# A change to a kernel

A Trainium2 kernel in Tile. Each change is traced through the code before it is run; then its result is given, and at the end why.

## The reference

~~~python
import numpy as np
import jax
import jax.numpy as jnp
def _softmax(x, axis=-1):
    return jax.nn.softmax(x, axis=axis)
def _gelu(x):
    return jax.nn.gelu(x, approximate=True)
def _silu(x):
    return jax.nn.silu(x)
def _sigmoid(x):
    return jax.nn.sigmoid(x)
def _layernorm(x, axis=-1, eps=1e-05):
    m = jnp.mean(x, axis=axis, keepdims=True)
    v = jnp.var(x, axis=axis, keepdims=True)
    return (x - m) / jnp.sqrt(v + eps)
def _scatter_add(tgt, idx, src, axis=0):
    return tgt.at[idx].add(src)
def _segment_sum(src, seg, n):
    return jax.ops.segment_sum(src, seg, n)
kernel_name = 'mk_sandwich_d1_jaxref_r8_c21502'
def setup_inputs(seed: int=0):
    np.random.seed(seed)
    _w = jnp.asarray
    def _L0_attn_setup():
        import jax, jax.numpy as jnp
        import numpy as np
        Q_DIM = 512
        N_HEADS = 32
        HEAD_DIM = 128
        INNER = N_HEADS * HEAD_DIM
        EPS = 1e-06
        def rms_norm(x, w):
            xf = x.astype(jnp.float32)
            var = jnp.mean(xf * xf, axis=-1, keepdims=True)
            return (w.astype(jnp.float32) * xf * jax.lax.rsqrt(var + EPS)).astype(x.dtype)
        key = jax.random.key(seed)
        ks = jax.random.split(key, 12)
        s = 1.0 / np.sqrt(Q_DIM)
        return {'hidden_states': jax.random.normal(ks[0], (2, 256, Q_DIM), dtype=jnp.float32), 'Wq': jax.random.normal(ks[1], (Q_DIM, INNER), dtype=jnp.float32) * s, 'bq': jnp.zeros((INNER,), dtype=jnp.float32), 'Wk': jax.random.normal(ks[2], (Q_DIM, INNER), dtype=jnp.float32) * s, 'bk': jnp.zeros((INNER,), dtype=jnp.float32), 'Wv': jax.random.normal(ks[3], (Q_DIM, INNER), dtype=jnp.float32) * s, 'bv': jnp.zeros((INNER,), dtype=jnp.float32), 'Wo': jax.random.normal(ks[4], (INNER, Q_DIM), dtype=jnp.float32) * s, 'bo': jnp.zeros((Q_DIM,), dtype=jnp.float32), 'gq': jnp.ones((INNER,), dtype=jnp.float32), 'gk': jnp.ones((INNER,), dtype=jnp.float32)}
    _L0_attn_in = _L0_attn_setup()
    def _L0_ffn_setup():
        import jax, jax.numpy as jnp
        import numpy as np
        MAX_THRESHOLD = 1.0 / 8.0
        SCALING = 32.0 / 16.0
        key = jax.random.key(seed)
        ks = jax.random.split(key, 8)
        B_, S, D, O, E, R = (4, 256, 512, 512, 8, 16)
        sd = 1.0 / np.sqrt(D)
        return {'x': jax.random.normal(ks[0], (B_, S, D), jnp.float32), 'W_base': jax.random.normal(ks[1], (O, D), jnp.float32) * sd, 'b_base': jax.random.normal(ks[2], (O,), jnp.float32) * 0.01, 'W_gate': jax.random.normal(ks[3], (E, D), jnp.float32) * sd, 'W_thr': jax.random.normal(ks[4], (1, D), jnp.float32) * sd, 'b_thr': jax.random.normal(ks[5], (1,), jnp.float32) * 0.01, 'A': jax.random.normal(ks[6], (E, R, D), jnp.float32) * sd, 'B': jax.random.normal(ks[7], (O,), jnp.float32)[None, :, None] * jnp.zeros((E, O, R), jnp.float32) + jax.random.normal(jax.random.fold_in(key, 7), (E, O, R), jnp.float32) * (1.0 / np.sqrt(R))}
    _L0_ffn_in = _L0_ffn_setup()
    _d = {'L0_attn_hidden_states': _L0_attn_in['hidden_states'], 'L0_attn_Wq': _L0_attn_in['Wq'], 'L0_attn_bq': _L0_attn_in['bq'], 'L0_attn_Wk': _L0_attn_in['Wk'], 'L0_attn_bk': _L0_attn_in['bk'], 'L0_attn_Wv': _L0_attn_in['Wv'], 'L0_attn_bv': _L0_attn_in['bv'], 'L0_attn_Wo': _L0_attn_in['Wo'], 'L0_attn_bo': _L0_attn_in['bo'], 'L0_attn_gq': _L0_attn_in['gq'], 'L0_attn_gk': _L0_attn_in['gk'], 'L0_ffn_W_base': _L0_ffn_in['W_base'], 'L0_ffn_b_base': _L0_ffn_in['b_base'], 'L0_ffn_W_gate': _L0_ffn_in['W_gate'], 'L0_ffn_W_thr': _L0_ffn_in['W_thr'], 'L0_ffn_b_thr': _L0_ffn_in['b_thr'], 'L0_ffn_A': _L0_ffn_in['A'], 'L0_ffn_B': _L0_ffn_in['B']}
    _x0 = _d['L0_attn_hidden_states']
    _d['L0_attn_hidden_states'] = jax.random.normal(jax.random.fold_in(jax.random.key(seed), 1), (2, 512, 512), dtype=_x0.dtype)
    del _x0
    return _d
def reference(L0_attn_hidden_states, L0_attn_Wq, L0_attn_bq, L0_attn_Wk, L0_attn_bk, L0_attn_Wv, L0_attn_bv, L0_attn_Wo, L0_attn_bo, L0_attn_gq, L0_attn_gk, L0_ffn_W_base, L0_ffn_b_base, L0_ffn_W_gate, L0_ffn_W_thr, L0_ffn_b_thr, L0_ffn_A, L0_ffn_B):
    def _L0_attn_ref(hidden_states, Wq, bq, Wk, bk, Wv, bv, Wo, bo, gq, gk):
        import jax, jax.numpy as jnp
        import numpy as np
        Q_DIM = 512
        N_HEADS = 32
        HEAD_DIM = 128
        INNER = N_HEADS * HEAD_DIM
        EPS = 1e-06
        def rms_norm(x, w):
            xf = x.astype(jnp.float32)
            var = jnp.mean(xf * xf, axis=-1, keepdims=True)
            return (w.astype(jnp.float32) * xf * jax.lax.rsqrt(var + EPS)).astype(x.dtype)
        B, S, _ = hidden_states.shape
        q = hidden_states @ Wq + bq
        k = hidden_states @ Wk + bk
        v = hidden_states @ Wv + bv
        q = rms_norm(q, gq)
        k = rms_norm(k, gk)
        q = q.reshape(B, S, N_HEADS, HEAD_DIM).transpose(0, 2, 1, 3)
        k = k.reshape(B, S, N_HEADS, HEAD_DIM).transpose(0, 2, 1, 3)
        v = v.reshape(B, S, N_HEADS, HEAD_DIM).transpose(0, 2, 1, 3)
        scale = 1.0 / np.sqrt(HEAD_DIM)
        attn = jnp.einsum('bhqd,bhkd->bhqk', q.astype(jnp.float32), k.astype(jnp.float32)) * scale
        attn = jax.nn.softmax(attn, axis=-1)
        out = jnp.einsum('bhqk,bhkd->bhqd', attn, v.astype(jnp.float32))
        out = out.transpose(0, 2, 1, 3).reshape(B, S, INNER).astype(hidden_states.dtype)
        return out @ Wo + bo
    def _L0_ffn_ref(x, W_base, b_base, W_gate, W_thr, b_thr, A, B):
        import jax, jax.numpy as jnp
        import numpy as np
        MAX_THRESHOLD = 1.0 / 8.0
        SCALING = 32.0 / 16.0
        base = jnp.einsum('bsd,od->bso', x, W_base) + b_base
        D = x.shape[-1]
        xf = x.reshape(-1, D)
        gate_logits = jax.nn.softmax(xf @ W_gate.T, axis=-1)
        thresholds = jax.nn.sigmoid(xf @ W_thr.T + b_thr) * MAX_THRESHOLD
        adapted = gate_logits - thresholds
        selected = (adapted >= 0).astype(x.dtype)
        weights = adapted * selected
        wsum = jnp.sum(weights, axis=-1, keepdims=True)
        wsum = jnp.where(wsum == 0, jnp.ones_like(wsum), wsum)
        weights = weights / wsum
        h = jnp.einsum('nd,erd->ner', xf, A)
        moe = jnp.einsum('ner,ne,eor->no', h, weights, B) * SCALING
        out = base + moe.reshape(base.shape)
        return out
    x = L0_attn_hidden_states
    x = x + _layernorm(_L0_attn_ref(_layernorm(x, axis=-1), L0_attn_Wq, L0_attn_bq, L0_attn_Wk, L0_attn_bk, L0_attn_Wv, L0_attn_bv, L0_attn_Wo, L0_attn_bo, L0_attn_gq, L0_attn_gk), axis=-1)
    x = x + _layernorm(_L0_ffn_ref(_layernorm(x, axis=-1), L0_ffn_W_base, L0_ffn_b_base, L0_ffn_W_gate, L0_ffn_W_thr, L0_ffn_b_thr, L0_ffn_A, L0_ffn_B), axis=-1)
    return x
_drawn_inputs = setup_inputs
def setup_inputs(seed=0):
    import zlib
    import numpy as np
    out = dict(_drawn_inputs(seed))
    spreads = {'L0_attn_bq': (0.0, 0.1),
     'L0_attn_bk': (0.0, 0.8),
     'L0_attn_bv': (0.0, 0.1),
     'L0_attn_bo': (0.0, 0.1),
     'L0_attn_gq': (1.0, 0.2),
     'L0_attn_gk': (1.0, 0.2)}
    factors = {'L0_ffn_b_base': 8.0}
    for name, (base, spread) in spreads.items():
        noise = np.random.default_rng([zlib.crc32(name.encode()), seed]).standard_normal(out[name].shape)
        drawn = base * np.exp(spread * noise) if base else spread * noise
        out[name] = jnp.asarray(drawn.astype(out[name].dtype))
    for name, factor in factors.items():
        out[name] = (out[name] * factor).astype(out[name].dtype)
    return out
~~~

## The kernel

This version passes the check below. Parts that the changes do not touch are left out, as marked.

~~~python
from contextlib import ExitStack
import concourse.bass as bass
import concourse.tile as tile
from concourse import mybir
from concourse.bass import ts
from concourse.bass_isa import ReduceOp
from concourse.masks import make_identity
from concourse._compat import with_exitstack
F32 = mybir.dt.float32
AF = mybir.ActivationFunctionType
ALU = mybir.AluOpType
AX = mybir.AxisListType
P = 128
S = 512
D = 512
H = 32
INNER = H * P
NT = S // P
NK = D // P
GH = 4
E, R = 8, 16
ET = mybir.EngineType
IN_ORDER = {ET.PE, ET.DVE, ET.Activation, ET.Pool}
LN_EPS = 1e-5
RMS_EPS = 1e-6
@with_exitstack
def kernel_body(ctx: ExitStack, tc: tile.TileContext, x, wq, wk, wv, wo, vecs, rows, wbase, gates, bexp, out):
    nc = tc.nc
    B = x.shape[0]
    N = H * B
# ... lines 31 to 43 stand in the diff
    def tt(name):
        return tmp.tile([P, 512], F32, tag="tmp", name=name)
    def wide(name):
        return spool.tile([P, NT, 512], F32, tag="wide", name=name)
    turn_of = [0]
    def pt(name, tag=None):
        if tag is None:
            tag = ("ps", "aux")[turn_of[0] % 2]
            turn_of[0] += 1
        return psum.tile([P, 512], F32, tag=tag, name=name)
    def load_x(b, t, name):
        xt = xpool.tile([P, D], F32, tag="x", name=f"{name}{b}_{t}")
        nc.sync.dma_start(out=xt, in_=x[b, ts(t, P), :])
        return xt
    def load_w(src, name):
        w = wpool.tile([P, 4, 512], F32, tag="w", name=name)
        nc.sync.dma_start(out=w, in_=src.rearrange("(c p) f -> p c f", p=P))
        return w
    xs = [[load_x(b, t, "x") for t in range(NT)] for b in range(B)]
    wq0 = load_w(wq[:, ts(0, GH * P)], "w_q0")
    ident = const.tile([P, P], F32, tag="ident", name="ident")
    make_identity(nc, ident)
    ones = const.tile([P, P], F32, tag="ones", name="ones")
    nc.gpsimd.memset(ones, 1.0)
    epst = const.tile([P, 3], F32, tag="epst", name="epst")
    nc.gpsimd.memset(epst[:, 0:1], LN_EPS)
    nc.gpsimd.memset(epst[:, 1:2], RMS_EPS)
    nc.gpsimd.memset(epst[:, 2:3], P * RMS_EPS)
    vec = const.tile([P, 5, H], F32, tag="vec", name="vec")
    nc.sync.dma_start(out=vec, in_=vecs)
    bq, bk, bv = (vec[:, i, :] for i in range(3))
    row = const.tile([P, 2 * D + 1], F32, tag="row", name="row")
    nc.sync.dma_start(out=row, in_=rows.partition_broadcast(P))
    bo_b, bbase_b, bthr = row[:, 0:D], row[:, D : 2 * D], row[:, 2 * D : 2 * D + 1]
    nbthr = const.tile([P, 1], F32, tag="nbthr", name="nbthr")
    def norms(srcs, name):
        waiting = []
        def ready():
            i, mv, rs = waiting.pop(0)
            nc.vector.reciprocal(rs, rs)
            shift = small.tile([P, 1], F32, tag="shift", name=f"shift_{name}_{i}")
            nc.vector.scalar_tensor_tensor(shift, mv[:, 0:1], -1.0, rs, ALU.mult, ALU.mult)
            return i, rs, shift
        for i, src in enumerate(srcs):
            st = small.tile([P, 6], F32, tag="st", name=f"st_{name}_{i}")
            mv = small.tile([P, 2], F32, tag="mv", name=f"mv_{name}_{i}")
            nc.vector.bn_stats(st, src)
            nc.vector.bn_aggr(mv, st)
            rs = small.tile([P, 1], F32, tag="rs", name=f"rs_{name}_{i}")
            nc.scalar.activation(rs, mv[:, 1:2], AF.Sqrt, bias=epst[:, 0:1], scale=1.0)
            waiting.append((i, mv, rs))
            if i > 0:
                yield ready()
        yield ready()
    def norm_transposed(tiles, name, tag):
        n = wide(f"n_{name}")
        pss = [pt(f"nt_{name}_{c}", tag) for c in range(NK)]
        for i, rs, shift in norms(tiles, name):
            nc.scalar.activation(n[:, i, :], tiles[i], AF.Identity, bias=shift, scale=rs)
            for c in range(NK):
                nc.tensor.transpose(pss[c][:, ts(i, P)], n[:, i, ts(c, P)], ident)
        outs = []
        for c in range(NK):
            o = npool.tile([P, 512], F32, tag="nT", name=f"nT_{name}_{c}")
            if c % 2 == 0:
                nc.vector.tensor_copy(o, pss[c])
            else:
                nc.scalar.copy(o, pss[c])
            outs.append(o)
        return outs
    def token_sums(xTs):
        (b11, b21), (b12, b22) = ((xT[0:2], xT[2:4]) for xT in xTs)
        t1, t2, t3, t4 = (
            [xpool.tile([P, 512], F32, tag="x", name=f"t{i + 1}_{c}") for c in range(2)] for i in range(4)
        )
        for c in range(2):
            nc.vector.tensor_tensor(t1[c], b12[c], b11[c], ALU.subtract)
            nc.vector.tensor_tensor(t2[c], b22[c], t1[c], ALU.subtract)
            nc.vector.tensor_tensor(t3[c], b22[c], b12[c], ALU.subtract)
            nc.vector.tensor_tensor(t4[c], b21[c], t2[c], ALU.subtract)
        return [t1, t2, t3, t4]
    def weight_sums(w, name):
        a11, a12, a21, a22 = w[:, 0:2, 0:256], w[:, 2:4, 0:256], w[:, 0:2, 256:512], w[:, 2:4, 256:512]
        out = [vpool.tile([P, 2, 256], F32, tag="v", name=f"s{i + 1}_{name}") for i in range(4)]
        s1, s2, s3, s4 = out
        nc.gpsimd.tensor_tensor(s1, a21, a22, ALU.add)
        nc.gpsimd.tensor_tensor(s2, s1, a11, ALU.subtract)
# ... lines 131 to 137 stand in the diff
        for g in range(G):
            a11, a12, a22, s1, s2, s3, s4 = parts
            if g + 1 < G:
                w = load_w(w_src[:, ts(g + 1, GH * P)], f"w_{name}{g + 1}")
                parts = weight_sums(w, f"{name}{g + 1}")
            def product(i, a, x, j):
                ps = pt(f"p{i}_{name}{g}_{j}")
                for c in range(2):
                    nc.tensor.matmul(ps, a[:, c, ts(j, P)], x[c], start=(c == 0), stop=(c == 1))
                return ps
            def column(v, j):
                return v[:, g * GH + j : g * GH + j + 1]
            def tile_of(what, j):
                return opool.tile([P, 512], F32, tag="o", name=f"{what}_{name}{g}_{j}")
            def head(b, j):
                return pool.tile([P, 512], F32, tag=name, name=f"{name}{b}_{g * GH + j}")
            def keep_it(o, b, j):
                h = g * GH + j
                if b not in begun:
                    begun.add(b)
                    nc.scalar.activation(accs[b], o, AF.Square)
                else:
# ... lines 160 to 167 stand in the diff
            for j in two:
                ps = product(1, a11, xTs[0][0:2], j)
                nc.scalar.activation(u1[j], ps, AF.Identity, bias=column(bias, j), scale=1.0)
            for j in two:
                ps = product(2, a12, xTs[0][2:4], j)
                o = head(0, j)
                nc.vector.tensor_tensor(o, ps, u1[j], ALU.add)
                keep_it(o, 0, j)
            if len(xTs) < B:
# ... lines 177 to 201 stand in the diff
                nc.vector.tensor_tensor(o, ps, u2[j], ALU.add)
                keep_it(o, 1, j)
            yield g
    def attention():
        xTs = [norm_transposed(xs[0], "a0", "aux")]
        nc.vector.tensor_scalar(nbthr, bthr, -1.0, None, ALU.mult)
        gqk = const.tile([P, H], F32, tag="gqk", name="gqk")
        nc.vector.tensor_tensor(gqk, vec[:, 3, :], vec[:, 4, :], ALU.mult)
        same = const.tile([P, 4, 32], F32, tag="same", name="same")
        for i in range(4):
# ... lines 212 to 238 stand in the diff
                nc.tensor.matmul(ssk[:, t : t + 1], acck[b][:, ts(t, P)], ones[:, 0:1], start=True, stop=True)
            nc.scalar.activation(rks[b], ssk[:, 0:NT], AF.Sqrt, bias=epst[:, 2:3], scale=float(P) / INNER)
            nc.vector.reciprocal(rks[b], rks[b])
        vs, wos = {}, {}
# ... lines 243 to 310 stand in the diff
                nc.sync.dma_start(out=v, in_=keptv[b, g, t])
                vs[b, g, t] = v
        qs, kk = {}, {}
        def fetch(i):
            h, b = divmod(i, B)
# ... lines 316 to 326 stand in the diff
            s = wide(f"s{b}_{h}")
            for k in range(NT):
# ... lines 329 to 347 stand in the diff
            nc.vector.transpose(dT, d)
            part = small.tile([P, 16], F32, tag="part", name=f"part{i}")
            nc.vector.tensor_reduce(part, dT.rearrange("p (j r) -> p j r", r=32), AX.X, ALU.add)
            return part
        def reciprocals(i, part):
            psd = pt(f"psd{i}", "ps")
            nc.tensor.matmul(psd[:, 0:16], same.rearrange("p i c -> p (i c)"), part, start=True, stop=True)
            inv = small.tile([P, 16], F32, tag="inv", name=f"inv{i}")
            nc.vector.reciprocal(inv, psd[:, 0:16])
            r = tt(f"r{i}")
            nc.vector.transpose(
                r.rearrange("p (j c) -> p j c", c=32), inv.unsqueeze(2).to_broadcast([P, 16, 32])
            )
            return r
        def below_top(i):
            s, top = ss[i], ms[i]
            nc.vector.tensor_tensor(s, s, top.unsqueeze(1).to_broadcast([P, NT, 512]), ALU.subtract)
        def exponentials(i):
            nc.scalar.activation(ss[i], ss[i], AF.Exp)
        os = {}
        def weighted(i):
            h, b = divmod(i, B)
            g, j = divmod(h, GH)
            po = pt(f"o{b}_{h}", "aux")
            for k in range(NT):
                nc.tensor.matmul(po, vs[b, g, k][:, ts(j, P)], ss[i][:, k, :], start=(k == 0), stop=(k == NT - 1))
            return po
        def divided(i, po, r):
            h, b = divmod(i, B)
            o = opool.tile([P, 512], F32, tag="o", name=f"oh{b}_{h}")
# ... lines 378 to 384 stand in the diff
            for j in range(GH):
# ... lines 386 to 409 stand in the diff
                fetch(i + 3)
            if n == 2:
# ... lines 412 to 441 stand in the diff
        for add in adds:
            add()
        adds = [outward(NG - 1, NT + n, "aux") for n in range(NT)]
        for b in range(B):
            x2 = ys[b * NT : (b + 1) * NT]
            for _ in residual(again[b], x2, f"r{b}"):
                pass
            if b == 0:
                first = ffn(0, x2, wb, gate_sb, bexp_sb)
                next(first)
                for add in adds:
                    add()
                next(first)
            else:
                second = ffn(1, x2, wb, gate_sb, bexp_sb)
                for part in (second, first, first, second, second):
                    next(part)
                for _ in first:
                    pass
                for _ in second:
                    pass
    def residual(xts, ys, name):
        waiting = []
        def add():
            i, rs = waiting.pop(0)
            nc.vector.scalar_tensor_tensor(ys[i], ys[i], rs, xts[i], ALU.mult, ALU.add)
            return i
        for i, rs, shift in norms(ys, name):
            nc.scalar.activation(xts[i], xts[i], AF.Identity, bias=shift, scale=1.0)
            if waiting:
                yield add()
            waiting.append((i, rs))
        yield add()
    def ffn(b, xs, w, gate_sb, bexp_sb):
        xT = norm_transposed(xs, f"f{b}", "ps" if b == 0 else "aux")
        yield
        hs = wide(f"hs{b}")[:, :, 0 : E * R + E + 1]
        for t in range(NT):
            ps = pt(f"hg{b}_{t}", "aux")
            for c in range(NK):
                nc.tensor.matmul(
                    ps[:, 0 : E * R + E + 1], xT[c][:, ts(t, P)], gate_sb[:, c, :], start=(c == 0), stop=(c == NK - 1)
                )
            nc.scalar.copy(hs[:, t, :], ps[:, 0 : E * R + E + 1])
        pss = []
        for t in range(NT):
            ps = pt(f"f{b}_{t}", "ps")
            for c in range(NK):
                nc.tensor.matmul(ps, xT[c][:, ts(t, P)], w[:, c, :], start=(c == 0), stop=False)
            pss.append(ps)
        yield
        def sm(name, n=NT):
            return small.tile([P, n], F32, tag=name, name=f"{name}{b}", bufs=1)
        def per_token(v):
            return v.unsqueeze(2).to_broadcast([P, NT, E])
        gl = hs[:, :, E * R : E * R + E]
        mx = sm("gmx")
        nc.vector.tensor_reduce(mx, gl, AX.X, ALU.max)
        ew = small.tile([P, NT, E], F32, tag="ew", name=f"ew{b}", bufs=1)
        nc.vector.tensor_tensor(ew, gl, per_token(mx), ALU.subtract)
        nc.scalar.activation(ew, ew, AF.Exp)
        thr = sm("thr")
        nc.scalar.activation(thr, hs[:, :, E * R + E], AF.Exp, bias=nbthr, scale=-1.0)
        nc.vector.tensor_scalar(thr, thr, 8.0, 8.0, ALU.mult, ALU.add)
        nc.vector.reciprocal(thr, thr)
        se = sm("gse")
        nc.vector.tensor_reduce(se, ew, AX.X, ALU.add)
        nc.vector.reciprocal(se, se)
        nc.vector.tensor_tensor(ew, ew, per_token(se), ALU.mult)
        nc.vector.tensor_tensor(ew, ew, per_token(thr), ALU.subtract)
        nc.vector.tensor_scalar(ew, ew, 0.0, None, ALU.max)
        ws = sm("gws")
        nc.vector.tensor_reduce(ws, ew, AX.X, ALU.add)
        iz = sm("giz")
        nc.vector.tensor_scalar(iz, ws, 0.0, None, ALU.is_equal)
        nc.vector.tensor_tensor(ws, ws, iz, ALU.add)
        nc.vector.reciprocal(ws, ws)
        nc.vector.tensor_scalar(ws, ws, 2.0, None, ALU.mult)
        nc.vector.tensor_tensor(ew, ew, per_token(ws), ALU.mult)
        pst = pt(f"hT{b}", "aux")
        for t in range(NT):
            hw = tt(f"hw{b}_{t}")
            nc.vector.tensor_tensor(
                hw[:, 0 : E * R].rearrange("p (e r) -> p e r", r=R),
                hs[:, t, 0 : E * R].rearrange("p (e r) -> p e r", r=R),
                ew[:, t, :].unsqueeze(2).to_broadcast([P, E, R]),
                ALU.mult,
            )
            nc.tensor.transpose(pst[:, ts(t, P)], hw[:, 0:P], ident)
        yield
        hT = tt(f"hwT{b}")
        nc.scalar.copy(hT, pst)
        zs = []
        for t in range(NT):
            nc.tensor.matmul(pss[t], hT[:, ts(t, P)], bexp_sb, start=False, stop=True)
            z = vpool.tile([P, 512], F32, tag="v", name=f"z{b}_{t}")
            nc.vector.tensor_tensor(z, pss[t], bbase_b, ALU.add)
            zs.append(z)
        yield
        for t in residual(xs, zs, f"z{b}"):
            nc.sync.dma_start(out=out[b, ts(t, P), :], in_=zs[t])
# ... lines 543 to 548 left out
):
# ... lines 550 to 553 left out
    arrays = {
        "x": L0_attn_hidden_states,
        "wq": L0_attn_Wq,
        "wk": L0_attn_Wk,
        "wv": L0_attn_Wv,
        "wo": L0_attn_Wo,
        "vecs": np.stack([np.asarray(v).reshape(H, P).T for v in head_vectors], axis=1),
        "rows": np.concatenate([np.asarray(v).reshape(-1) for v in (L0_attn_bo, L0_ffn_b_base, L0_ffn_b_thr)]),
        "wbase": np.asarray(L0_ffn_W_base).T,
        "gates": np.concatenate(
            [np.asarray(L0_ffn_A).reshape(E * R, D), np.asarray(L0_ffn_W_gate), np.asarray(L0_ffn_W_thr)], axis=0
        ).T,
        "bexp": np.asarray(L0_ffn_B).transpose(0, 2, 1).reshape(E * R, D),
# ... lines 567 to 570 left out
    args = [nc.dram_tensor(k, v.shape, mybir.dt.from_np(v.dtype), kind="ExternalInput").ap() for k, v in arrays.items()]
    args.append(nc.dram_tensor("out", shape, F32, kind="ExternalOutput").ap())
# ... lines 573 to 576 left out
~~~

## The check

Each version is built for the chip and then run in the instruction-level simulator with its race detector on. The run must end, and the outputs must be finite and agree with the reference within bounds. A version can fail by a data race, a semaphore race, a deadlock, NaN or inf, wrong values, a read of memory that it has not written, or a refusal by the build. The simulator fills memory that was never written with NaN and refuses most reads of bytes that still belong to an earlier tile. Tile gives a tile its slot at its first write; tiles of one tag take their slots in the order in which the code first writes them, while other ready work may be reordered; a deadlock over slots is found when the kernel is built.

## Change 1, to the kernel above

~~~diff
--- before.py
+++ after.py
@@ -31,13 +31,16 @@
     const = ctx.enter_context(tc.tile_pool(name="const", bufs=1))
     xpool = ctx.enter_context(tc.tile_pool(name="xpool", bufs=B * NT))
     npool = ctx.enter_context(tc.tile_pool(name="npool", bufs=B * NK))
-    vpool = ctx.enter_context(tc.tile_pool(name="vpool", bufs=2 * B * NT))
+    ypool = ctx.enter_context(tc.tile_pool(name="ypool", bufs=B * NT))
+    upool = ctx.enter_context(tc.tile_pool(name="upool", bufs=7))
+    vpool = ctx.enter_context(tc.tile_pool(name="vpool", bufs=3 * NT))
     qpool = ctx.enter_context(tc.tile_pool(name="qpool", bufs=5))
     kpool = ctx.enter_context(tc.tile_pool(name="kpool", bufs=5))
-    opool = ctx.enter_context(tc.tile_pool(name="opool", bufs=GH * B + 8))
+    opool = ctx.enter_context(tc.tile_pool(name="opool", bufs=GH * B + 5))
     spool = ctx.enter_context(tc.tile_pool(name="spool", bufs=3))
     tmp = ctx.enter_context(tc.tile_pool(name="tmp", bufs=6))
-    wpool = ctx.enter_context(tc.tile_pool(name="wpool", bufs=4))
+    wpool = ctx.enter_context(tc.tile_pool(name="wpool", bufs=2))
+    hpool = ctx.enter_context(tc.tile_pool(name="hpool", bufs=3))
     small = ctx.enter_context(tc.tile_pool(name="small", bufs=4))
     psum = ctx.enter_context(tc.tile_pool(name="psum", bufs=4, space=bass.MemoryType.PSUM))
     dram = ctx.enter_context(tc.tile_pool(name="dram", bufs=1, space=bass.MemoryType.DRAM))
@@ -131,7 +134,7 @@
         nc.gpsimd.tensor_tensor(s3, a11, a21, ALU.subtract)
         nc.gpsimd.tensor_tensor(s4, a12, s2, ALU.subtract)
         return [a11, a12, a22] + out
-    def project(xTs, sums, w_src, bias, step, name, pool, keep, accs, w, gain=None):
+    def project(xTs, sums, w_src, bias, step, name, pool, keep, accs, w, between=lambda: None):
         G = H // GH
         begun = set()
         parts = weight_sums(w, f"{name}0")
@@ -160,8 +163,6 @@
                     sq = tt(f"sq_{name}{b}_{h}")
                     nc.scalar.activation(sq, o, AF.Square)
                     nc.gpsimd.tensor_tensor(accs[b], accs[b], sq, ALU.add)
-                if gain is not None:
-                    nc.scalar.activation(o, o, AF.Copy, scale=gain[:, h : h + 1])
                 nc.sync.dma_start(out=keep[b, h], in_=o)
             two = range(2)
             u1 = [tile_of("u1", j) for j in two]
@@ -177,25 +178,30 @@
                 xTs.append(norm_transposed(xs[1], "a1", "aux"))
                 sums.extend(token_sums(xTs))
             t1, t2, t3, t4 = sums
+            between()
             u2 = [tile_of("u2", j) for j in two]
             for j in two:
                 ps = product(6, s2, t2, j)
                 nc.vector.tensor_tensor(u2[j], ps, u1[j], ALU.add)
+            between()
             u3 = [tile_of("u3", j) for j in two]
             for j in two:
                 ps = product(7, s3, t3, j)
                 nc.vector.scalar_tensor_tensor(u3[j], ps, column(step, j), u2[j], ALU.add, ALU.add)
+            between()
             for j in two:
                 ps = product(4, a22, t4, j)
                 o = head(0, j + 2)
                 nc.vector.tensor_tensor(o, ps, u3[j], ALU.add)
                 keep_it(o, 0, j + 2)
+            between()
             for j in two:
                 ps = product(5, s1, t1, j)
                 o = head(1, j + 2)
                 nc.vector.tensor_tensor(o, ps, u3[j], ALU.add)
                 nc.vector.tensor_tensor(u2[j], ps, u2[j], ALU.add)
                 keep_it(o, 1, j + 2)
+            between()
             for j in two:
                 ps = product(3, s4, xTs[1][2:4], j)
                 o = head(1, j)
@@ -212,27 +218,56 @@
             rows32 = slice(32 * i, 32 * i + 32)
             for j in range(4):
                 nc.vector.tensor_copy(same[rows32, j, :], ident[rows32, rows32])
-        rqs = [const.tile([P, 512], F32, tag=f"rq{b}", name=f"rq{b}") for b in range(B)]
+        rqs = [ypool.tile([P, 512], F32, tag="y", name=f"rq{b}") for b in range(B)]
         rks = [const.tile([P, NT], F32, tag=f"rk{b}", name=f"rk{b}") for b in range(B)]
         keptq = dram.tile([B, H, P, 512], F32, tag="q", name="keptq")
         keptk = dram.tile([B, H, P, 512], F32, tag="k", name="keptk")
-        accq = [const.tile([P, 512], F32, tag=f"accq{b}", name=f"accq{b}") for b in range(B)]
-        acck = [const.tile([P, 512], F32, tag=f"acck{b}", name=f"acck{b}") for b in range(B)]
+        G = GH * B
+        NG = H // GH
+        accq = [ypool.tile([P, 512], F32, tag="y", name=f"accq{b}") for b in range(B)]
+        acck = [ypool.tile([P, 512], F32, tag="y", name=f"acck{b}") for b in range(B)]
         steps = const.tile([P, 2, H], F32, tag="steps", name="steps")
         for i in range(2):
             of, to = (v.rearrange("p (g j) -> p g j", j=GH) for v in (vec[:, i, :], steps[:, i, :]))
             nc.vector.tensor_tensor(to[:, :, 0:2], of[:, :, 2:4], of[:, :, 0:2], ALU.subtract)
+        keptw = dram.tile([NG // 2, 4, 2, P, 512], F32, tag="w", name="keptw")
+        wvq = wv.rearrange("(k c p) (q f) -> k c p q f", p=P, c=2, f=512)
+        def value_sums(p, c):
+            a11, a12, a21, a22 = ws = [kpool.tile([P, 512], F32, tag="k", name=f"a{i}_v{p}_{c}") for i in range(4)]
+            for w, (q, k) in zip(ws, ((0, 0), (0, 1), (1, 0), (1, 1))):
+                nc.sync.dma_start(out=w, in_=wvq[k, c, :, 2 * p + q, :])
+            s1, s3, s4 = a22, a21, a12
+            s2 = kpool.tile([P, 512], F32, tag="k", name=f"s2_v{p}_{c}")
+            nc.gpsimd.tensor_tensor(s1, a21, a22, ALU.add)
+            nc.gpsimd.tensor_tensor(s2, s1, a11, ALU.subtract)
+            nc.gpsimd.tensor_tensor(s3, a11, a21, ALU.subtract)
+            nc.gpsimd.tensor_tensor(s4, a12, s2, ALU.subtract)
+            for i, w in enumerate((s1, s2, s3, s4)):
+                nc.sync.dma_start(out=keptw[p, i, c], in_=w)
+        keptqs = dram.tile([B, H, P, 512], F32, tag="qs", name="keptqs")
+        def scaled(i):
+            h, b = divmod(i, B)
+            q = qpool.tile([P, 512], F32, tag="q", name=f"qr{b}_{h}")
+            nc.sync.dma_start(out=q, in_=keptq[b, h])
+            nc.vector.scalar_tensor_tensor(q, q, gqk[:, h : h + 1], rqs[b], ALU.mult, ALU.mult)
+            nc.sync.dma_start(out=keptqs[b, h], in_=q)
+        pending = []
+        def scale_some():
+            for _ in range(2):
+                if pending:
+                    scaled(pending.pop(0))
         sums4 = []
-        for _ in project(xTs, sums4, wq, bq, steps[:, 0, :], "q", qpool, keptq, accq, wq0, gqk):
-            pass
+        for g in project(xTs, sums4, wq, bq, steps[:, 0, :], "q", qpool, keptq, accq, wq0):
+            value_sums(g // 2, g % 2)
         wk0 = load_w(wk[:, ts(0, GH * P)], "w_k0")
-        for g in project(xTs, sums4, wk, bk, steps[:, 1, :], "k", kpool, keptk, acck, wk0):
+        for g in project(xTs, sums4, wk, bk, steps[:, 1, :], "k", kpool, keptk, acck, wk0, between=scale_some):
             if g == 0:
                 for b in range(B):
                     ssq = pt(f"ssq{b}")
                     nc.tensor.matmul(ssq, ones, accq[b], start=True, stop=True)
                     nc.scalar.activation(rqs[b], ssq, AF.Sqrt, bias=epst[:, 1:2], scale=1.0 / INNER)
                     nc.vector.reciprocal(rqs[b], rqs[b])
+                pending.extend(range(N))
         def key_scales(b):
             ssk = pt(f"ssk{b}")
             for t in range(NT):
@@ -243,68 +278,55 @@
         def load_wo(g):
             wos[g] = load_w(wo[ts(g, GH * P), :], f"wo{g}")
         keptv = dram.tile([B, H // GH, NT, P, 512], F32, tag="v", name="keptv")
-        def value_weights(p):
-            wa, wb = (load_w(wv[:, ts(2 * p + i, GH * P)], f"wv{2 * p + i}") for i in range(2))
-            a11, a12, a21, a22 = ([w[:, i + c, :] for c in range(2)] for w in (wa, wb) for i in (0, 2))
-            s1, s2, s3, s4 = (
-                [vpool.tile([P, 512], F32, tag="v", name=f"s{i + 1}_v{p}_{c}") for c in range(2)] for i in range(4)
-            )
-            for c in range(2):
-                nc.gpsimd.tensor_tensor(s1[c], a21[c], a22[c], ALU.add)
-                nc.gpsimd.tensor_tensor(s2[c], s1[c], a11[c], ALU.subtract)
-                nc.gpsimd.tensor_tensor(s3[c], a11[c], a21[c], ALU.subtract)
-                nc.gpsimd.tensor_tensor(s4[c], a12[c], s2[c], ALU.subtract)
-            return a11, a12, a22, s1, s2, s3, s4
         def values():
             t1, t2, t3, t4 = sums4
             (b11, b21), (_, b22) = ((xT[0:2], xT[2:4]) for xT in xTs)
-            parts = value_weights(0)
-            for p in range(H // GH // 2):
-                a11, a12, a22, s1, s2, s3, s4 = parts
-                for tiles in ((0, 1), (2, 3)):
-                    def product(i, a, x, t):
-                        ps = pt(f"v{i}_{p}_{t}")
-                        for c in range(2):
-                            nc.tensor.matmul(ps, x[c][:, ts(t, P)], a[c], start=(c == 0), stop=(c == 1))
-                        return ps
-                    def tile_of(what, t):
-                        return opool.tile([P, 512], F32, tag="o", name=f"{what}_v{p}_{t}")
-                    def keep(b, half, t, ps, u):
-                        o = tile_of(f"o{b}{half}", t)
-                        nc.vector.tensor_tensor(o, ps, u, ALU.add)
-                        nc.sync.dma_start(out=keptv[b, 2 * p + half, t], in_=o)
-                    u1, u2, u3 = {}, {}, {}
-                    for t in tiles:
-                        ps = product(1, a11, b11, t)
-                        u1[t] = tile_of("u1", t)
-                        nc.scalar.copy(u1[t], ps)
-                    yield
-                    for t in tiles:
-                        keep(0, 0, t, product(2, a12, b21, t), u1[t])
-                    yield
-                    for t in tiles:
-                        ps = product(6, s2, t2, t)
-                        u2[t] = tile_of("u2", t)
-                        nc.vector.tensor_tensor(u2[t], ps, u1[t], ALU.add)
-                    yield
-                    for t in tiles:
-                        ps = product(7, s3, t3, t)
-                        u3[t] = tile_of("u3", t)
-                        nc.vector.tensor_tensor(u3[t], ps, u2[t], ALU.add)
-                    yield
-                    for t in tiles:
-                        keep(0, 1, t, product(4, a22, t4, t), u3[t])
-                    yield
-                    for t in tiles:
-                        ps = product(5, s1, t1, t)
-                        keep(1, 1, t, ps, u3[t])
-                        nc.vector.tensor_tensor(u2[t], ps, u2[t], ALU.add)
-                    if tiles[0] > 0 and p + 1 < H // GH // 2:
-                        parts = value_weights(p + 1)
-                    yield
-                    for t in tiles:
-                        keep(1, 0, t, product(3, s4, b22, t), u2[t])
-                    yield
+            def weights(p, i):
+                w = hpool.tile([P, 2, 512], F32, tag="h", name=f"w{i}_v{p}")
+                if i in (1, 2, 4):
+                    q, k = ((0, 0), (0, 1), None, (1, 1))[i - 1]
+                    nc.sync.dma_start(out=w, in_=wvq[k, :, :, 2 * p + q, :].rearrange("c p f -> p c f"))
+                else:
+                    nc.sync.dma_start(out=w, in_=keptw[p, {5: 0, 6: 1, 7: 2, 3: 3}[i]].rearrange("c p f -> p c f"))
+                return w
+            order = ((1, b11), (2, b21), (6, t2), (7, t3), (4, t4), (5, t1), (3, b22))
+            todo = [(p, tiles, i, x) for p in range(NG // 2) for tiles in ((0, 1), (2, 3)) for i, x in order]
+            ws = [weights(p, i) for p, _, i, _ in todo[0:2]]
+            u1, u2, u3 = {}, {}, {}
+            for n, (p, tiles, i, x) in enumerate(todo):
+                w = ws.pop(0)
+                if n + 2 < len(todo):
+                    ws.append(weights(todo[n + 2][0], todo[n + 2][2]))
+                for t in tiles:
+                    ps = pt(f"v{i}_{p}_{t}", "aux")
+                    for c in range(2):
+                        nc.tensor.matmul(ps, x[c][:, ts(t, P)], w[:, c, :], start=(c == 0), stop=(c == 1))
+                    def tile_of(what):
+                        return upool.tile([P, 512], F32, tag="u", name=f"{what}_v{p}_{t}")
+                    def exits(i=i, p=p, t=t, ps=ps, tile_of=tile_of):
+                        def keep(b, half, u):
+                            o = tile_of(f"o{b}{half}")
+                            nc.vector.tensor_tensor(o, ps, u, ALU.add)
+                            nc.sync.dma_start(out=keptv[b, 2 * p + half, t], in_=o)
+                        if i == 1:
+                            u1[t] = tile_of("u1")
+                            nc.scalar.copy(u1[t], ps)
+                        elif i == 2:
+                            keep(0, 0, u1[t])
+                        elif i == 6:
+                            u2[t] = u1[t]
+                            nc.vector.tensor_tensor(u2[t], ps, u1[t], ALU.add)
+                        elif i == 7:
+                            u3[t] = tile_of("u3")
+                            nc.vector.tensor_tensor(u3[t], ps, u2[t], ALU.add)
+                        elif i == 4:
+                            keep(0, 1, u3[t])
+                        elif i == 5:
+                            keep(1, 1, u3[t])
+                            nc.vector.tensor_tensor(u2[t], ps, u2[t], ALU.add)
+                        else:
+                            keep(1, 0, u2[t])
+                    yield exits
         def fetch_v(b, g):
             for t in range(NT):
                 v = vpool.tile([P, 512], F32, tag="v", name=f"v{b}_{g}_{t}")
@@ -316,11 +338,8 @@
             k = kpool.tile([P, 512], F32, tag="k", name=f"kh{b}_{h}")
             nc.sync.dma_start(out=k, in_=keptk[b, h])
             q = qpool.tile([P, 512], F32, tag="q", name=f"qh{b}_{h}")
-            nc.sync.dma_start(out=q, in_=keptq[b, h])
+            nc.sync.dma_start(out=q, in_=keptqs[b, h])
             qs[i], kk[i] = q, k
-        def scaled(i):
-            h, b = divmod(i, B)
-            nc.gpsimd.tensor_tensor(qs[i], qs[i], rqs[b], ALU.mult)
         ss, ms = {}, {}
         def scores(i):
             h, b = divmod(i, B)
@@ -329,19 +348,23 @@
                 ps = pt(f"pss{b}_{h}_{k}", "ps")
                 nc.tensor.matmul(ps, kk[i][:, ts(k, P)], qs[i], start=True, stop=True)
                 nc.scalar.activation(s[:, k, :], ps, AF.Copy, scale=rks[b][:, k : k + 1])
-            m = tt(f"m{b}_{h}")
+            ss[i] = s
+        def top_of(i):
+            if i == N:
+                return
+            s = ss[i]
+            m = tt(f"m{i}")
             nc.vector.tensor_tensor(m, s[:, 0, :], s[:, 1, :], ALU.max)
             nc.vector.tensor_tensor(m, m, s[:, 2, :], ALU.max)
             nc.vector.tensor_tensor(m, m, s[:, 3, :], ALU.max)
-            top = tt(f"top{b}_{h}")
-            nc.gpsimd.partition_all_reduce(top, m, P, ReduceOp.max)
-            ss[i], ms[i] = s, top
+            ms[i] = tt(f"top{i}")
+            nc.gpsimd.partition_all_reduce(ms[i], m, P, ReduceOp.max)
         def sums(i):
             s = ss[i]
             d = tt(f"d{i}")
-            nc.gpsimd.tensor_tensor(d, s[:, 0, :], s[:, 1, :], ALU.add)
-            nc.gpsimd.tensor_tensor(d, d, s[:, 2, :], ALU.add)
-            nc.gpsimd.tensor_tensor(d, d, s[:, 3, :], ALU.add)
+            nc.vector.tensor_tensor(d, s[:, 0, :], s[:, 1, :], ALU.add)
+            nc.vector.tensor_tensor(d, d, s[:, 2, :], ALU.add)
+            nc.vector.tensor_tensor(d, d, s[:, 3, :], ALU.add)
             return d
         def turned(i, d):
             dT = tt(f"dT{i}")
@@ -378,7 +401,7 @@
             nc.vector.tensor_tensor(o, po, r, ALU.mult)
             nc.scalar.activation(o, o, AF.Identity, bias=bv[:, h : h + 1], scale=1.0)
             os[b, h] = o
-        ys = [xpool.tile([P, 512], F32, tag="x", name=f"y{n}") for n in range(B * NT)]
+        ys = [ypool.tile([P, 512], F32, tag="y", name=f"y{n}") for n in range(B * NT)]
         def outward(g, n, tag=None):
             b, t = divmod(n, NT)
             ps = pt(f"psy{b}_{g}_{t}", tag or "aux")
@@ -386,24 +409,21 @@
                 o = os[b, g * GH + j]
                 nc.tensor.matmul(ps, o[:, ts(t, P)], wos[g][:, j, :], start=(j == 0), stop=(j == GH - 1))
             return lambda: nc.vector.tensor_tensor(ys[n], ps, bo_b if g == 0 else ys[n], ALU.add)
-        G = GH * B
-        NG = H // GH
         v_steps = values()
-        steps_of_v, kept_back = 7 * 2 * NG // 2, 14
-        for n in range(steps_of_v - kept_back):
-            next(v_steps)
-            if n in (1, 2):
-                key_scales(n - 1)
-            if n == steps_of_v - kept_back - 6:
+        for n in range(28):
+            next(v_steps)()
+            if n in (2, 4):
+                key_scales(n // 2 - 1)
+            if n == 12:
                 for i in range(3):
                     fetch(i)
-                for i in range(2):
-                    scaled(i)
-            if n == steps_of_v - kept_back - 4:
+            if n == 18:
                 scores(0)
+                top_of(0)
         for b in range(B):
             fetch_v(b, 0)
-        po = d = None
+        left = 28 * (NG // 2 - 1)
+        po = None
         for i in range(N):
             g, n = divmod(i, G)
             if i + 3 < N:
@@ -412,30 +432,33 @@
                 load_wo(g)
             if n >= G - 2 and g + 1 < NG:
                 fetch_v(n - G + 2, g + 1)
-            if i + 2 < N:
-                scaled(i + 2)
+            part = turned(i - 1, sums(i - 1)) if i > 0 else None
             below_top(i)
             if i + 1 < N:
                 scores(i + 1)
             exponentials(i)
-            for _ in range(14 * (i + 1) // G - 14 * i // G if i < G else 0):
-                next(v_steps)
+            if i > 0:
+                divided(i - 1, po, reciprocals(i - 1, part))
+            exits = []
+            want = 28 * (i + 1) // G if i < G else 28 + 56 * (i + 1 - G) // (5 * G)
+            while left and 84 - left < want:
+                exits.append(next(v_steps))
+                left -= 1
             adds = [outward(g - 1, n)] if g > 0 else []
-            part = turned(i - 1, d) if i > 0 else None
-            for add in adds:
-                add()
-            last, po = po, weighted(i)
-            if i > 0:
-                divided(i - 1, last, reciprocals(i - 1, part))
-            d = sums(i)
-        divided(N - 1, po, reciprocals(N - 1, turned(N - 1, d)))
+            top_of(i + 1)
+            for work in exits + adds:
+                work()
+            po = weighted(i)
+        divided(N - 1, po, reciprocals(N - 1, turned(N - 1, sums(N - 1))))
         again = [[kpool.tile([P, 512], F32, tag="k", name=f"xr{b}_{t}") for t in range(NT)] for b in range(B)]
         for b in range(B):
             for t in range(NT):
                 nc.sync.dma_start(out=again[b][t], in_=x[b, ts(t, P), :])
         wb = load_w(wbase, "wb")
-        we = wpool.tile([P, 4 * 512], F32, tag="w", name="we")
-        bexp_sb, gate_sb = we[:, 0:D], we[:, D : D + NK * (E * R + E + 1)].rearrange("p (c f) -> p c f", c=NK)
+        bexp_sb = hpool.tile([P, 2, 512], F32, tag="h", name="bexp_sb")[:, 0, :]
+        gate_sb = hpool.tile([P, 1024], F32, tag="h", name="gate_sb")[:, 0 : NK * (E * R + E + 1)].rearrange(
+            "p (c f) -> p c f", c=NK
+        )
         nc.sync.dma_start(out=gate_sb, in_=gates.rearrange("(c p) f -> p c f", p=P))
         nc.sync.dma_start(out=bexp_sb, in_=bexp)
         adds = [outward(NG - 1, n, "ps") for n in range(NT)]
~~~

### Trace

1. Hunks in order.
- Pools: `ypool` (8 × 2 KiB), `upool` (7 × 2), `hpool` (3 × 4) are new. `vpool` goes 16→12, `opool` 16→13, `wpool` 4→2.
- `project`: the gain is dropped and `between()` is called five times per group.
- `rqs`, `accq`, `acck` move to tag "y". `value_sums` (tag "k") fills DRAM `keptw`. `scaled` fills DRAM `keptqs`.
- `values()` is rewritten: weights in tag "h", results in "u", PSUM in "aux", with deferred `exits`.
- `fetch` reads `keptqs`. `top_of` is split from `scores`. `sums` moves to the Vector engine. `ys` moves to tag "y".
- Main loop: new order, and 84 value steps spread over 48 heads.
- `gate_sb` and `bexp_sb` move to tag "h".

2. Space. The large pools before were 16+16+32+10+10+32+24+12+32 = 184 KiB, plus six 2 KiB const tiles = 196. After: x16, n16, y16, u14, v24, q10, k10, o26, s24, tmp12, w16, h12 = 196 KiB. The removed const tiles are exactly those six, so the total equals the one that fitted.

3. Does `value_sums` compute the old sums in place? `s1, s3, s4 = a22, a21, a12`. s1 overwrites a22 after reading it, s2 uses s1 and a11, s3 overwrites a21 (already used by s1), and s4 overwrites a12. Old a12 was `wa[:, 2 + c]`; now (q,k) = (0,1), the same columns and rows. It takes five tiles of tag "k" in five slots, each freed by its store or last read. Groups g = 0..7 give p = g//2, c = g%2, which covers `keptw[4,4,2]`. The map `{5: 0, 6: 1, 7: 2, 3: 3}` picks s1, s2, s3, s4 as products 5, 6, 7, 3 need. This place is sound.

4. Are all 64 queries scaled before `fetch` reads `keptqs`? `pending.extend(range(N))` runs at the yield of k group 0. Groups 1..7 call `scale_some` 5 × 7 = 35 times, two each, so 70 ≥ 64. `rqs` is written before the extend. The operation q·gqk·rq has an SBUF scalar column and SBUF tensors, legal on the Vector engine, and equals the old gain times scale.

5. Tag "y": first writes are accq0, accq1, acck0, acck1, rq0, rq1, then ys0..7. Two slots are free for ys0 and ys1. The others reuse slots freed by the ssq matmuls, `key_scales` and the last `scaled`, all earlier in the code. No cycle arises.

6. Tag "v": 8 tiles of group g plus 4 at n = 6 make 12. At n = 7 the next four need `vs[0, g]`, whose last reader is `weighted` at n = 6, already issued. Tag "o": at n = 3 there are 8 old + 3 new = 11. After `outward(g-1, 3)` four are freed, and at n = 7 the count is 4 + 7 = 11 ≤ 13. Tag "w": wo(g-1) and wo(g) make two, and at the end wo(7) and wb. Tag "h": n, n+1, n+2 make three, and the slot of n is released by its matmuls.

7. PSUM "aux", 4 banks. For i < 8, at most 28·(i+1)//8 increments = 4 exits are open, and the previous `po` is already read by `divided`. Exits then run before `weighted`. For i ≥ 8 there are at most 2 exits plus one outward. It fits.

8. Closures. `exits` binds i, p, t, ps by default arguments, and `keep` sits inside it, so `keptv[b, 2 * p + half, t]` is right even after the generator advances. `tile_of` binds p and t late, but they affect only the name. Repeated names occur whenever a default variable name is used in a loop, so this looks harmless. `u2[t] = u1[t]` overwrites u1 after product 2 has used it. Tag "u": four held (u1/u2, u3 for two t) plus up to three `o` fit in 7.

9. Is each value block written to `keptv` before `fetch_v` reads it? B = 2, so G = 8, NG = 8, N = 64. The first 28 steps fill p = 0, groups 0 and 1. For i < 8 another 28 fill p = 1; group 2 is first fetched at i = 14. For i ≥ 8, `want` is `28 + 56 * (i + 1 - G) // (5 * G)`. At i = 27 that is 28 + 56·20//40 = 56, so p = 2 is complete; group 4 is fetched from i = 30. Both are in time.

10. p = 3 (groups 6 and 7) takes steps 57..84. Tiles (2,3) take 71..84: product 1: 71–72, 2: 73–74, 6: 75–76, 7: 77–78, 4: 79–80, 5: 81–82, 3: 83–84. Group 6 is fetched in group 5: i = 46 (n = 6) runs `fetch_v(0, 6)`, i = 47 (n = 7) runs `fetch_v(1, 6)`.
- Before i = 46, i = 45 had want = 28 + 56·38//40 = 28 + 53 = 81. The b = 0 stores come from products 2 and 4, up to step 80, so `fetch_v(0, 6)` is covered.
- At i = 46: 56·39//40 = 54, want = 82.
- At i = 47 `fetch_v(n - G + 2, g + 1)` stands above the `while left` loop. Steps 83 and 84 are still to come. They are product 3, `keep(1, 0, u2[t])`, which writes `keptv[1, 6, 2]` and `keptv[1, 6, 3]`.

11. Could the dependency tracking close this? It orders accesses as traced: `nc.sync.dma_start(out=v, in_=keptv[b, g, t])` for t = 2, 3 is traced first and the stores later, so the store waits for the read. No earlier code writes these two DRAM blocks, since the steps of p = 3 alone reach index 6. The fetch therefore reads never-written DRAM on every schedule. `vs[1, 6, 2]` and `vs[1, 6, 3]` then feed `weighted` for heads 24..27 of batch 1.

12. Remaining places. `bexp_sb` is 512 columns of a 4 KiB tile; `gate_sb` takes 4·137 = 548 of 1024; both are loaded before the ffn. `top_of(N)` returns at once. `turned(i - 1, sums(i - 1))` follows `exponentials(i - 1)` in the code. Slots hold.

13. Weighing: the pools, PSUM and arithmetic hold. The schedule of value steps finishes one head too late for batch 1 of group 6. The expected failure is a read of the never-written blocks `keptv[1, 6, 2:4]`; if that read were let through, NaN would follow in the attention output.

Verdict before the run: it reads memory that it has not written, or goes out of bounds (chance of passing: 4 in 100).

### Result

The version produced NaN or inf.

~~~text
NonfiniteError: keptv_2541 has 65536 nan elements, 100%
~~~

## Trying a fix

Step 10 found this fault: `keptv_2541` is the DRAM tensor `keptv`, and 65536 = 128 × 512 elements make one block, such as `keptv[1, 6, 2]`. The last two exits must be traced by i = 46; a divisor of `5 * G - 1` supplies that.

~~~diff
--- before.py
+++ after.py
@@ -441,5 +441,5 @@
                 divided(i - 1, po, reciprocals(i - 1, part))
             exits = []
-            want = 28 * (i + 1) // G if i < G else 28 + 56 * (i + 1 - G) // (5 * G)
+            want = 28 * (i + 1) // G if i < G else 28 + 56 * (i + 1 - G) // (5 * G - 1)
             while left and 84 - left < want:
                 exits.append(next(v_steps))
~~~

At i = 46 the count becomes 28 + 56 · 39 // 39 = 84, so both last stores precede `fetch_v(1, 6)` at i = 47. At i = 27 it is still 56, and at i = 45 it is 82, past step 80. No head after i = 7 takes more than two value steps, so three banks of "aux" serve steps and outward, and no slot count grows. What remains is a second fault in parts left out or hidden by the NaN. Chance of passing: 90 in 100.

The patched version passed the check.

The patched version passed, which confirms the cause and the count of 84 at i = 46; it was not run on a chip. The patch cures the fault, since both late stores are now traced before the fetch. It gives up no part of the change: the value steps still spread over the heads, and the last of them end one head earlier. The last stores are traced one head before the fetch, with no head to spare. Groups 2 and 4 were already in time, so no other place needs mending.

## Why change 1 failed

A traced read is served only by stores traced before it, and `fetch_v(n - G + 2, g + 1)` stands above `while left and 84 - left < want:` within a head, so the quota of the head before decides. On a chip the same loads would precede their stores and return whatever the DRAM held (not run). The kernel before the change took its last 14 steps within i < G, long before group 6 was fetched.

The trace in hindsight. The forecast before the run was right. Step 10 decided the case by setting the quota at i = 46 against the fetch at i = 47, and step 11 showed that no earlier code stores the two blocks; both hold. Step 13 named the unwritten read first and NaN second; the run reports it as NaN. Step 8's remark that late-bound tile names look harmless was a guess. The patched version keeps those names, which settles it for this check. It also keeps the pools of steps 2 and 6 and the PSUM use of step 7.

To carry over. When producer steps are spread over a loop by a quota formula, compute the quota at the iteration before each fetch, and check whether the fetch stands above or below the producing loop within an iteration.
